# A change to a kernel

A Trainium2 kernel in raw Bass. Each change is traced through the code before it is run; then its result is given, and at the end why.

## The inputs

The reference program's inputs, by name, type and shape:

~~~text
L0_attn_x: float32 [4, 1024, 256]
L0_attn_conv_w: float32 [256, 1, 4]
L0_attn_conv_b: float32 [256]
L0_attn_Win: float32 [256, 80]
L0_attn_b_in: float32 [80]
L0_attn_Wout: float32 [16, 256]
L0_attn_b_out: float32 [256]
L0_attn_A_log: float32 [16]
L0_ffn_gate_w: float32 [8, 256]
L0_ffn_gate_b: float32 [8]
L0_ffn_w1: float32 [8, 256, 1024]
L0_ffn_b1: float32 [8, 1024]
L0_ffn_w2: float32 [8, 1024, 256]
L0_ffn_b2: float32 [8, 256]
L1_attn_a: float32 [64, 64]
L1_attn_b: float32 [64, 64]
L1_attn_c: float32 [64, 64]
L1_ffn_w_gate: float32 [704, 256]
L1_ffn_w_up: float32 [704, 256]
L1_ffn_w_down: float32 [256, 704]
~~~

## The kernel

This version passes the check below. Parts that the changes do not touch are left out, as marked.

~~~python
from contextlib import ExitStack
import concourse.bass as bass
from concourse import mybir
F32 = mybir.dt.float32
I32 = mybir.dt.int32
U32 = mybir.dt.uint32
ALU = mybir.AluOpType
ACT = mybir.ActivationFunctionType
AX_X = mybir.AxisListType.X
P = 128
B, L, D = 4, 1024, 256
TB = L // P
NT = B * TB
KT = D // P
LN_EPS = 1e-5
# ... lines 16 to 21 stand in the diff
SLOT_TILES = 2 * NT + E - 1
TAB = SLOT_TILES + 2
# ... lines 24 to 26 left out
NK, KD = 64, 64
CH = D // NK
UNITS = 2 * NT
# ... lines 30 to 36 stand in the diff
SHIFTS = 3
CARRY = TB - 1
# ... lines 39 to 46 left out
A_EPS = 1e-4
def build(nc, x, conv_w, conv_b, Win, b_in, Wout, b_out, A_log, gate_w, gate_b, w1, b1, w2, b2,
          ka, kb, kc, w_gate, w_up, w_down, out):
    ctx = ExitStack()
    with ctx:
# ... lines 52 to 57 left out
        k_rows = nc.dram_tensor("k_rows", [NK, 2 * P], F32, kind="Internal").ap()
        o_rows = nc.dram_tensor("o_rows", [NK, KD + P], F32, kind="Internal").ap()
        t_rows = nc.dram_tensor("t_rows", [P, NK, P], F32, kind="Internal").ap()
        w_rows = nc.dram_tensor("w_rows", [NK, P, KD], F32, kind="Internal").ap()
        v_rows = nc.dram_tensor("v_rows", [SHIFTS, NK, KD, KD], F32, kind="Internal").ap()
        x_tiles = x.rearrange("b (j p) d -> p (b j) d", p=P)
# ... lines 64 to 72 left out
        W2 = sb("W2", [P, E * HT * D])
        R = sb("R", [P, R_SIZE])
        X = sb("X", [P, NT, D])
        ident = sb("ident", [P, P])
# ... lines 77 to 79 left out
        rstd = sb("rstd", [P, NT])
        minus = sb("minus", [P, NT])
        stats = sb("stats", [P, 4, 6])
        neghalf = sb("neghalf", [P, 4])
        kac = sb("kac", [P, 2, KD])
# ... lines 85 to 91 left out
        def carve(region, at, *shape):
            n = 1
            for s in shape:
                n *= s
            v = region[:, at[0]:at[0] + n]
            at[0] += n
            if len(shape) > 1:
                names = "abcdef"[:len(shape)]
                v = v.rearrange("p (" + " ".join(names) + ") -> p " + " ".join(names),
                                **dict(zip(names, shape)))
            return v
        at = [0]
        Xf = X[:, :, :].rearrange("p i d -> p (i d)")
# ... lines 105 to 109 left out
        wq_w, wq_m = carve(Xf, at, FI), carve(Xf, at, FI)
        kprod = carve(Xf, [at[0] - 2 * FI], 8, KD)
        wq_max = carve(Xf, at, FI // FB)
# ... lines 113 to 120 stand in the diff
        s_na, s_e, s_l, s_dA, s_Ab, s_Q, s_t1, s_t2 = [carve(W2, at, NT, NS) for _ in range(8)]
        at = [0]
        scanA = carve(R, at, L)
        scanC = carve(R, at, L)
        winr = carve(R, at, KT, 5 * NS)
        w48b = carve(R, at, KT, PROJ)
        cw = carve(R, at, KT, TAPS)
        cb = carve(R, at, KT)
        binr = carve(R, at, 5 * NS)
        bin48 = carve(R, at, PROJ)
        alog = carve(R, at, NS)
        a_exp = carve(R, at, NS)
        a_neg = carve(R, at, NS)
        a_small = carve(R, at, NS)
        a_safe = carve(R, at, NS)
        a_inv = carve(R, at, NS)
        a_mask = carve(R, at, NS).bitcast(I32)
        woR = carve(R, at, D)
        gwr = carve(R, at, D)
        gwT = carve(R, at, KT, E)
# ... lines 141 to 147 stand in the diff
        kanorm = carve(R, at, KD)
        kmask = carve(R, at, 1)
        zero_rows = carve(R, at, D)
        before = carve(R, at, P)
# ... lines 152 to 154 left out
        at = [shared]
        r_p, r_t, r_oh1, r_oh2, r_p2, r_M, r_exc, r_slot = [carve(R, at, NT * E) for _ in range(8)]
# ... lines 157 to 176 left out
        T0 = R[:, 0:NK * P].rearrange("p (h n) -> p h n", h=NK)
        at = [0]
        G = carve(W1, at, NK, KD)
        assert at[0] <= W1_CUR
        at = [W1_CUR]
        vw = carve(W1, at, VROWS, KD + 1)
        at = [W1_CUR]
        wgu = [carve(W1, at, FT, D) for _ in range(2)]
        wdn = carve(W1, at, KT, FI)
        Vm = [V_first] + [carve(W1, at, PAIRS, KD) for _ in range(SHIFTS - 1)]
        O = carve(W1, at, PAIRS, P)
        at = [W1_CUR]
# ... lines 189 to 201 left out
        nb3, nb4 = [[carve(W1, at, 1) for _ in range(2)] for _ in range(2)]
        st3, st4 = carve(W1, at, 6), carve(W1, at, 6)
        assert at[0] <= O_AT
# ... lines 205 to 211 stand in the diff
        def bank(k):
            return psum[k // 2][:, k % 2, :]
        S = {}
        def s(name):
            if name not in S:
                S[name] = sem(name)
            return S[name]
        block = ctx.enter_context(nc.Block())
        ACT_CREDITS = ("hT_ready", "hT_ready")
        PE_CREDITS = ("y_done", "y_done", "down_done")
# ... lines 222 to 234 stand in the diff
                sp.dma_start(X[:, 4 * g:4 * g + 4, :], x_tiles[:, 4 * g:4 * g + 4, :]).then_inc(s(f"x_in{g}"), 16)
            sp.dma_start(vw[NK:P, 0, 1:], kb).then_inc(s("late_in"), 16)
# ... lines 237 to 243 stand in the diff
                sp.dma_start(woR[32 * b:32 * b + NS, :], Wout).then_inc(s("wo_in"), 16)
                sp.dma_start(woR[32 * b + NS:32 * b + NS + 1, :],
                             b_out.rearrange("(a n) -> a n", a=1)).then_inc(s("wo_in"), 16)
            sp.wait_ge(s("rows_zero"), 1)
            sp.dma_start(x1_rows[DUMMY:DUMMY + P, 0:D], zero_rows).then_inc(s("x1_stored"), 16)
# ... lines 249 to 257 stand in the diff
            for g in range(NT // 4):
                sp.wait_ge(s("x1_ready"), g + 1)
# ... lines 260 to 266 stand in the diff
            def expert_up(t, k, first=False):
                e = sp.value_load(tile_expert[0:1, bass.ds(t, 1)], min_val=0, max_val=E - 1)
                rows = w1[bass.ds(e, 1)].rearrange("a (k p) n -> p (a k) n", p=P)
# ... lines 270 to 272 left out
            sp.wait_ge(s("experts_ready"), 1)
# ... lines 274 to 286 stand in the diff
                             bass.AP(tensor=o_rows.tensor, offset=(2 * lo + par) * (KD + P) + 1,
                                     ap=[[1, KD], [2 * (KD + P), n], [1, P]])).then_inc(s("operators_in"), 16)
            def load_carry(m, par, lo):
                n = PAIRS // 2
                sp.dma_start(Vm[m][par * KD:(par + 1) * KD, lo:lo + n, :],
# ... lines 292 to 299 stand in the diff
            for t in range(2, SLOT_TILES):
# ... lines 301 to 304 left out
                if t == 20:
                    sp.wait_ge(s("v_step"), 2 * half)
                    store_w(half).then_inc(s("w_stored1"), 16)
                    sp.dma_start(v_rows[0], vw[0:NK, half:P, 1:]).then_inc(s("v_stored0"), 16)
                    sp.wait_ge(s("kk_done"), P // 8)
                    sp.dma_start(k_rows[:, P:2 * P], kk[NK:P, :]).then_inc(s("k_stored"), 16)
                    sp.dma_start(o_rows[:, KD:KD + P], kk[0:NK, :]).then_inc(s("k_stored"), 16)
                if t == 24:
# ... lines 313 to 322 stand in the diff
                    load_out(1, (t - 33) * 4)
                if t == 31:
                    sp.wait_ge(s("v_step"), 4 * half)
                    sp.dma_start(v_rows[1], vw[0:NK, half:P, 1:]).then_inc(s("v_stored1"), 16)
                if 41 <= t < 45:
                    load_carry(0, (t - 41) // 2, (t - 41) % 2 * (PAIRS // 2))
                if t == 50:
                    sp.wait_ge(s("v_step"), 8 * half)
                    sp.dma_start(v_rows[2], vw[0:NK, half:P, 1:]).then_inc(s("v_stored2"), 16)
# ... lines 332 to 342 left out
                    sp.dma_start(wdn, w_down.rearrange("(r p) n -> p r n", p=P)).then_inc(s("wq_in"), 16)
# ... lines 344 to 357 stand in the diff
                sp.dma_start(out_tiles[:, bass.ds(i, 1), :], X[:, bass.ds(i, 1), :]).then_inc(s("stored"), 16)
            sp.wait_ge(s("stored"), 16 * NT)
        @block.gpsimd
# ... lines 361 to 373 stand in the diff
                           allow_small_or_imprecise_dtypes=True).then_inc(s("pool_consts"), 1)
            nc.gpsimd.memset(neghalf[:, :], -0.5).then_inc(s("pool_consts"), 1)
            nc.gpsimd.memset(kones, 1.0).then_inc(s("pool_consts"), 1)
            nc.gpsimd.memset(vw[:, :, 0:1], 0.0).then_inc(s("pool_consts"), 1)
            nc.gpsimd.memset(woR, 0.0).then_inc(s("wo_zero"), 1)
            nc.gpsimd.memset(ABC.rearrange("p a b c d -> p (a b c d)"), 0.0).then_inc(s("pool_step"), 1)
            pool.wait_ge(s("pool_step"), 3)
            nc.gpsimd.memset(ABC[:, 1, :, :, NS:NS + 1], 1.0).then_inc(s("abc_ones"), 1)
            nc.gpsimd.memset(ABC[:, 2, :, :, NS:NS + 1], 1.0).then_inc(s("abc_ones"), 1)
# ... lines 383 to 454 left out
            def link(ins):
                steps["n"] += 1
                ins.then_inc(s("pool_link"), 1)
                pool.wait_ge(s("pool_link"), steps["base"] + steps["n"])
# ... lines 459 to 507 left out
        @block.scalar
# ... lines 509 to 531 stand in the diff
            nc.scalar.activation(s_l, s_e, ACT.Ln, bias=1.0).then_inc(s("soft_log"), 1)
            act.wait_ge(s("dA_ready"), 1)
            nc.scalar.activation(s_Ab, s_dA, ACT.Exp).then_inc(s("Abar_ready"), 1)
# ... lines 535 to 564 stand in the diff
            acts = [u for u in range(UNITS) if LO_OF[u % 8] == "act"]
            for n, u in enumerate(acts):
                if u >= LO_BUFS:
                    act.wait_ge(s("hot_used"), u - LO_BUFS + 1)
                nc.scalar.activation(hot_lo[u % LO_BUFS], iota[:, :], ACT.Square,
                                     bias=r_nlo[:, u % 2, u // 2:u // 2 + 1]).then_inc(s("act_square"), 1)
# ... lines 571 to 618 left out
            for k in range(KT):
# ... lines 620 to 622 left out
                nc.scalar.copy(wdnT[:, 0:FT - 1, k * P:(k + 1) * P], src[:, 0:FT - 1, :])
                nc.scalar.copy(wdnT[0:FLAST, FT - 1, k * P:(k + 1) * P], src[0:FLAST, FT - 1, :]).then_inc(s("wqT_ready"), 1)
            for g in range(NT // 4):
# ... lines 626 to 634 stand in the diff
            def gate_silu(i):
# ... lines 636 to 681 left out
        @block.tensor
# ... lines 683 to 691 stand in the diff
                        pe.wait_ge(s(f"x_in{(b * TB + 2 * jj) // 4}"), 16)
                    n = b * (TB // 2) + jj
                    if n >= 2:
                        pe.wait_ge(s("xT_ready"), n - 1)
                    for k in range(KT):
                        for j in range(2):
                            last = nc.tensor.transpose(bank(jj % 2)[:, 256 * k + P * j:256 * k + P * j + P],
                                                       X[:, b * TB + 2 * jj + j, k * P:(k + 1) * P], ident[:, :])
                    last.then_inc(s("x_transposed"), 1)
            def project(b):
                pe.wait_ge(s("convolved"), b + 1)
                if b == 0:
                    pe.wait_ge(s("w48_ready"), 1)
                if b >= 2:
                    pe.wait_ge(s("proj_read"), b - 1)
# ... lines 707 to 725 stand in the diff
            for kind in range(3):
                for j in range(TB):
                    last = nc.tensor.transpose(bank(2 * kind + j // 4)[:, P * (j % 4):P * (j % 4) + P],
                                               ABC[:, kind, j, :, :].rearrange("p b n -> p (b n)"), ident[:, :])
# ... lines 730 to 736 stand in the diff
                for i in range(4 * g, 4 * g + 4):
                    b, j = i // TB, i % TB
                    last = nc.tensor.matmul(psum[g % 2][:, (i % 4) // 2, 256 * (i % 2):256 * (i % 2) + 256],
# ... lines 740 to 778 stand in the diff
            count = {"pool": 0, "act": 0, "dve": 0}
            for u in range(UNITS):
                lo = LO_OF[u % 8]
                count[lo] += 1
                if lo == "pool":
                    pe.wait_ge(s("pool_lo"), count[lo])
                elif lo == "act":
                    pe.wait_ge(s("act_lo"), count[lo])
# ... lines 787 to 862 left out
            X4 = Xf.rearrange("p (b j d) -> p b j d", b=B, j=TB)
# ... lines 864 to 907 stand in the diff
            pe.wait_ge(s("wqT_ready"), n)
            pe.wait_ge(s("x2_ready"), NT // 4)
            pe.wait_ge(s("x2_ready_too"), NT // 4)
# ... lines 911 to 924 stand in the diff
                if not isinstance(i, int) or i:
# ... lines 926 to 988 left out
        def _(dve):
# ... lines 990 to 992 left out
            def link(ins):
                chain[0] += 1
                ins.then_inc(s(scope["sem"]), 1)
                dve.wait_ge(s(scope["sem"]), scope["base"] + chain[0])
# ... lines 997 to 999 left out
            V.tensor_copy(ksum[:, 3:4], ksum[:, 0:1]).then_inc(s("ksum_ready"), 1)
# ... lines 1001 to 1008 left out
            V.tensor_scalar(w48b[:, :, NS:], w48b[:, :, NS:], 0.5, None, ALU.mult).then_inc(s("w48_ready"), 1)
            link(V.reciprocal(ksum[:, 1:2], ksum[:, 0:1]))
# ... lines 1011 to 1033 stand in the diff
                            last.then_inc(s("tap_added"), 1)
                            if k == KT - 1:
                                dve.wait_ge(s("tap_added"), KT * ((TAPS - 2) * b + tap))
                last.then_inc(s("convolved"), 1)
            def proj_out(b):
                dve.wait_ge(s("proj_done"), b + 1)
# ... lines 1040 to 1049 stand in the diff
            bcA = lambda v: v.unsqueeze(1).broadcast_to([P, NT, NS])
# ... lines 1051 to 1053 left out
            V.tensor_copy(perm(2), tiles(proj[:, :, 2 * NS:])).then_inc(s("abc_ready"), 1)
            dve.wait_ge(s("soft_log"), 1)
            link(V.scalar_tensor_tensor(out=s_t1, in0=delta, scalar=0.0, in1=s_l, op0=ALU.max, op1=ALU.add))
            V.tensor_tensor(s_dA, s_t1, bcA(a_neg), ALU.mult).then_inc(s("dA_ready"), 1)
# ... lines 1058 to 1065 left out
            V.tensor_tensor(perm(1), tiles(s_Q), tiles(proj[:, :, NS:2 * NS]), ALU.mult).then_inc(s("abc_ready"), 1)
            dve.wait_ge(s("scanA_ready"), 2)
            dve.wait_ge(s("abc_transposed"), 4)
            link(V.tensor_tensor_scan(scanC, scanA, psum[1][:, :, :].rearrange("p a n -> p (a n)"), 0.0, ALU.mult, ALU.add))
            dve.wait_ge(s("abc_transposed"), 6)
# ... lines 1071 to 1079 stand in the diff
                link(last)
# ... lines 1081 to 1083 left out
                V.tensor_scalar(ve[:, 4 * g:4 * g + 4], mv[:, 4 * g:4 * g + 4, 1], LN_EPS, None, ALU.add).then_inc(s(done), 1)
            def ln1_in(g):
                dve.wait_ge(s("y1_done"), g + 1)
                xs = X[:, 4 * g:4 * g + 4, :].rearrange("p i d -> p (i d)")
# ... lines 1088 to 1092 left out
                ln1_in(g)
# ... lines 1094 to 1102 stand in the diff
            link(V.tensor_reduce(r_red[:, 1, :], te(r_t), AX_X, ALU.add))
            link(V.reciprocal(r_red[:, 1, :], r_red[:, 1, :]))
            V.tensor_tensor(te(r_p), te(r_t), bt(r_red[:, 1, :]), ALU.mult).then_inc(s("probs_ready"), 1)
# ... lines 1106 to 1188 left out
            def quantize(dst, src, n, w):
# ... lines 1190 to 1201 left out
                link(V.tensor_tensor(ww, ww, mm, ALU.add))
                link(V.tensor_tensor(ww, ww, mm, ALU.subtract))
# ... lines 1204 to 1210 stand in the diff
                    taps(t)
# ... lines 1212 to 1229 left out
            for g in range(NT // 4):
                ln2_in(g)
# ... lines 1232 to 1245 stand in the diff
                return Xf[:, bass.ds(i * D, D)] if not isinstance(i, int) else Xf[:, i * D:(i + 1) * D]
# ... lines 1247 to 1252 left out
            def after(n):
                dve.wait_ge(s(scope["sem"]), scope["base"] + n)
# ... lines 1255 to 1374 left out
~~~

## The check

Each version is built for the chip and then run in the instruction-level simulator with its race detector on. The run must end, and the outputs must be finite and agree with the reference within bounds. A version can fail by a data race, a semaphore race, a deadlock, NaN or inf, wrong values, a read of memory that it has not written, or a refusal by the build. The simulator fills memory that was never written with NaN and refuses most reads of bytes that still belong to an earlier tile. The race detector takes semaphore waits and drains, with what follows from them, as order. Queue order serves between TensorE's matmuls and transposes, except in the row-tile case below; on another engine it does not order a compute instruction's write after an earlier compute instruction's read, whatever the distance. It also counts as data races, when nothing orders them, two engines on one PSUM bank and 32-partition quadrant, reads included; two matmuls from different row tiles of one tiling mode into one bank and quadrant; and two Pool instructions in which different Q7 cores both read or both write the same 16 partitions, the cores being counted from each operand's start partition. A wait on an engine's compute instruction covers its earlier compute instructions. Most reads of SBUF or PSUM bytes last written under another tensor's name are refused, padding included.

## Change 1, to the kernel above

~~~diff
--- before.py
+++ after.py
@@ -16,6 +16,7 @@
 NS = 16
 TAPS = 4
 PROJ = 3 * NS
+XC = 3
 E = 8
 H = 1024
 HT = H // P
@@ -30,7 +31,7 @@
 LO_BUFS = 32
 LO_OF = ("pool", "act", "dve", "dve", "pool", "act", "dve", "dve")
 PAIRS = NK // 2
-QUAD = 4
+QUAD = 8
 BATCHES = PAIRS // QUAD
 VROWS = P
 VLAST = 511
@@ -113,8 +114,8 @@
         wq_scale, wq_inv = [kk[:, k * (FI // FB):(k + 1) * (FI // FB)] for k in range(2)]
         assert at[0] <= NT * D
         at = [0]
-        xT = carve(W2, at, 2, KT, L + 4)
-        xc = carve(W2, at, 2, KT, L)
+        xT = carve(W2, at, B, KT, L + 4)
+        xc = carve(W2, at, XC, KT, L)
         proj = carve(W2, at, NT, PROJ)
         assert at[0] <= E * HT * D
         at = [0]
@@ -141,7 +142,8 @@
         gbr = carve(R, at, E)
         b1r = carve(R, at, P)
         x1T = carve(R, at, 4, KT, P)
-        lgT = [scanA[:, 0:4 * P], scanA[:, 4 * P:]]
+        woT = scanA[:, 0:KT * P].rearrange("p (k n) -> p k n", k=KT)
+        woG, gsum = winr[:, 0, 0:E], winr[:, 1, 0:E]
         kar = carve(R, at, KD)
         ksum = carve(R, at, 8)
         kones = carve(R, at, P)
@@ -205,7 +207,7 @@
         at = [0]
         wguT = [carve(W2, at, KT, FI) for _ in range(2)]
         wdnT = carve(W2, at, FT, D)
-        carried = [[carve(W2, at, QUAD, B, CARRY, CH) for _ in range(2)] for _ in range(SHIFTS + 1)]
+        carried = [[carve(W2, at, 2, QUAD // 2, B, CARRY, CH) for _ in range(2)] for _ in range(SHIFTS + 1)]
         assert at[0] <= E * HT * D
         psum = [ctx.enter_context(nc.psum_tensor(f"bank{k}", [P, 2, 512], F32)) for k in range(4)]
         w1_cur = [W1[:, k * KT * H:(k + 1) * KT * H].rearrange("p (k n) -> p k n", k=KT) for k in range(2)]
@@ -222,13 +224,14 @@
         DVE_CREDITS = ("y_biased", "v_step")
         @block.sync
         def _(sp):
+            sp.dma_start(X[:, 0:4, :], x_tiles[:, 0:4, :]).then_inc(s("x_in0"), 16)
             sp.dma_start(cw, conv_w.rearrange("(k p) o t -> p k (o t)", p=P)).then_inc(s("consts_in"), 16)
             sp.dma_start(cb, conv_b.rearrange("(k p) -> p k", p=P), allow_slow_non_contiguous=True).then_inc(s("consts_in"), 16)
-            sp.dma_start(X[:, 0:4, :], x_tiles[:, 0:4, :]).then_inc(s("x_in0"), 16)
             for k in range(KT):
                 sp.dma_start(winr[:, k, :], Win[k * P:(k + 1) * P, :]).then_inc(s("consts_in"), 16)
             sp.dma_start(binr, b_in.rearrange("(a n) -> a n", a=1).broadcast_to([P, 5 * NS])).then_inc(s("consts_in"), 16)
             sp.dma_start(alog, A_log.rearrange("(a n) -> a n", a=1).broadcast_to([P, NS])).then_inc(s("consts_in"), 16)
+            sp.dma_start(gwr[0:E, :], gate_w).then_inc(s("gw_in"), 16)
             for k in range(2):
                 sp.dma_start(kar[k * NK:(k + 1) * NK, :], ka).then_inc(s("consts_in"), 16)
             for g in range(1, NT // 4):
@@ -237,7 +240,6 @@
             for k in range(2):
                 sp.dma_start(kac[k * NK:(k + 1) * NK, 1, :], kc).then_inc(s("late_in"), 16)
             sp.dma_start(gbr, gate_b.rearrange("(a n) -> a n", a=1).broadcast_to([P, E])).then_inc(s("late_in"), 16)
-            sp.dma_start(gwr[0:E, :], gate_w).then_inc(s("late_in"), 16)
             sp.dma_start(b1r[0:E * HT, :], b1.rearrange("e (q p) -> (e q) p", p=P)).then_inc(s("late_in"), 16)
             sp.wait_ge(s("wo_zero"), 1)
             for b in range(B):
@@ -249,9 +251,10 @@
             sp.dma_start(x1_rows[DUMMY:DUMMY + P, D:D + E], zero_rows[:, 0:E]).then_inc(s("x1_stored"), 16)
             sp.dma_start(x2_rows[DUMMY:DUMMY + P, :], zero_rows).then_inc(s("x1_stored"), 16)
             sp.dma_start(k_rows[:, 0:P], zero_rows[0:NK, 0:P]).then_inc(s("k_stored"), 16)
-            sp.wait_ge(s("late_in"), 16 * 6)
+            sp.wait_ge(s("late_in"), 16 * 5)
             sp.dma_start(o_rows[:, 0:KD], kac[0:NK, 1, :]).then_inc(s("k_stored"), 16)
             sp.wait_ge(s("abc_ready"), 3)
+            sp.wait_ge(s("logits_x"), B)
             for e in range(E):
                 sp.dma_start(W2[:, e * HT * D:(e + 1) * HT * D].rearrange("p (k n) -> p k n", k=HT),
                              w2[e].rearrange("(k p) n -> p k n", p=P)).then_inc(s("w2_in"), 16)
@@ -260,7 +263,6 @@
                 sp.dma_start(x1_tiles[:, 4 * g:4 * g + 4, :], X[:, 4 * g:4 * g + 4, :]).then_inc(s("x1_stored"), 16)
                 sp.dma_start(x2_tiles[:, 4 * g:4 * g + 4, :], X[:, 4 * g:4 * g + 4, :]).then_inc(s("x1_stored"), 16)
             sp.wait_ge(s("x1_stored"), 16 * (3 + 2 * (NT // 4)))
-            sp.wait_ge(s("x1_transposed"), NT // 4)
             sp.dma_start(B2, b2.rearrange("(a e) n -> a (e n)", a=1).broadcast_to([P, E * D])).then_inc(s("b2_in"), 16)
             sp.wait_ge(s("probs_ready"), 1)
             sp.dma_start(p1_tiles, r_p.rearrange("p (t e) -> p t e", e=E), allow_slow_non_contiguous=True).then_inc(s("p1_stored"), 16)
@@ -274,13 +276,13 @@
             for t in range(2):
                 expert_up(t, t, first=True)
             def turn_direct(n):
-                sp.dma_start(t_rows[:, 8 * n:8 * n + 8, :].rearrange("p h n -> h p n"),
-                             bass.AP(tensor=k_rows.tensor, offset=8 * n * 2 * P + P, ap=[[2 * P, 8], [-1, P], [1, P]])
+                sp.dma_start(t_rows[:, 2 * QUAD * n:2 * QUAD * (n + 1), :].rearrange("p h n -> h p n"),
+                             bass.AP(tensor=k_rows.tensor, offset=2 * QUAD * n * 2 * P + P, ap=[[2 * P, 2 * QUAD], [-1, P], [1, P]])
                              ).then_inc(s(f"t_stored{n}"), 16)
             half = VROWS // 2
             def load_direct(n):
                 sp.wait_ge(s(f"t_stored{n}"), 16)
-                sp.dma_start(T0[:, 8 * n:8 * n + 8, :], t_rows[:, 8 * n:8 * n + 8, :]).then_inc(s("operators_in"), 16)
+                sp.dma_start(T0[:, 2 * QUAD * n:2 * QUAD * (n + 1), :], t_rows[:, 2 * QUAD * n:2 * QUAD * (n + 1), :]).then_inc(s("operators_in"), 16)
             def load_out(par, lo):
                 n = PAIRS // 2
                 sp.dma_start(O[par * KD:(par + 1) * KD, lo:lo + n, :],
@@ -292,8 +294,8 @@
                              bass.AP(tensor=v_rows.tensor, offset=(m * NK + 2 * lo + par) * KD * KD,
                                      ap=[[KD, KD], [2 * KD * KD, n], [1, KD]])).then_inc(s("operators_in"), 16)
             def load_in(n):
-                sp.dma_start(G[:, 8 * n:8 * n + 8, :],
-                             w_rows[8 * n:8 * n + 8, :, :].rearrange("h t p -> t h p")).then_inc(s(f"g_in{n}"), 16)
+                sp.dma_start(G[:, 2 * QUAD * n:2 * QUAD * (n + 1), :],
+                             w_rows[2 * QUAD * n:2 * QUAD * (n + 1), :, :].rearrange("h t p -> t h p")).then_inc(s(f"g_in{n}"), 16)
             def store_w(lo):
                 return sp.dma_start(bass.AP(tensor=w_rows.tensor, offset=(P - 1 - lo) * KD,
                                             ap=[[P * KD, NK], [-KD, half], [1, KD]]), vw[NK:P, lo:lo + half, 1:])
@@ -313,10 +315,10 @@
                     sp.wait_ge(s("p1_stored"), 16)
                     sp.wait_ge(s("k_stored"), 16 * 4)
                     sp.wait_ge(s("v_stored0"), 16)
-                if 24 <= t < 40 and t % 2 == 0:
-                    turn_direct((t - 24) // 2)
-                if 26 <= t < 42 and t % 2 == 0:
-                    load_direct((t - 26) // 2)
+                if 24 <= t < 40 and t % 4 == 0:
+                    turn_direct((t - 24) // 4)
+                if 26 <= t < 42 and t % 4 == 2:
+                    load_direct((t - 26) // 4)
                 if t in (25, 29):
                     load_out(0, (t - 25) * 4)
                 if t in (33, 37):
@@ -344,14 +346,13 @@
                 if 56 <= t < 64:
                     load_carry(1 + (t - 56) // 4, (t - 56) // 2 % 2, (t - 56) % 2 * (PAIRS // 2))
             sp.wait_ge(s("h_done"), 2 * SLOT_TILES)
-            for n in range(2):
-                load_in(n)
+            load_in(0)
             sp.wait_ge(s("wq_ready"), 2 * FT + 2 * KT)
             sp.wait_ge(s("scattered0"), 16 * (SLOT_TILES // 2 + 1))
             sp.wait_ge(s("scattered1"), 16 * (SLOT_TILES // 2))
             for g in range(NT // 4):
                 sp.dma_start(X[:, 4 * g:4 * g + 4, :], x2_tiles[:, 4 * g:4 * g + 4, :]).then_inc(s(f"x_in{g}"), 16)
-            for n in range(2, BATCHES):
+            for n in range(1, BATCHES):
                 load_in(n)
             with sp.Fori(0, NT) as i:
                 sp.wait_ge(s("rows_done"), i + 1)
@@ -361,13 +362,14 @@
         def _(pool):
             pool.sem_inc(s("y_free"), 2)
             nc.gpsimd.memset(ident[:, :], 0.0).then_inc(s("pool_step"), 1)
+            pool.wait_ge(s("pool_step"), 1)
+            nc.gpsimd.affine_select(out=ident[:, :], in_=ident[:, :], compare_op=ALU.not_equal, fill=1.0, base=0,
+                                    pattern=[[-1, P]], channel_multiplier=1).then_inc(s("ident_ready"), 1)
             nc.gpsimd.memset(before, 1.0).then_inc(s("pool_step"), 1)
             nc.gpsimd.memset(xT[:, :, :, 0:1], 0.0).then_inc(s("padded"), 1)
             nc.gpsimd.memset(xT[:, :, :, L + 1:L + 4], 0.0).then_inc(s("padded"), 1)
             nc.gpsimd.memset(xc[:, :, :, L - 1:L], 0.0).then_inc(s("padded"), 1)
             pool.wait_ge(s("pool_step"), 2)
-            nc.gpsimd.affine_select(out=ident[:, :], in_=ident[:, :], compare_op=ALU.not_equal, fill=1.0, base=0,
-                                    pattern=[[-1, P]], channel_multiplier=1).then_inc(s("pool_consts"), 1)
             nc.gpsimd.affine_select(out=before, in_=before, compare_op=ALU.is_gt, fill=0.0, base=0,
                                     pattern=[[1, P]], channel_multiplier=-1).then_inc(s("pool_consts"), 1)
             nc.gpsimd.iota(iota[:, :], pattern=[[1, P]], base=0, channel_multiplier=0,
@@ -509,23 +511,24 @@
         def _(act):
             for name in ACT_CREDITS:
                 act.sem_inc(s(name), 1)
-            act.wait_ge(s("consts_in"), 16 * 8)
-            nc.scalar.activation(a_exp, alog, ACT.Exp).then_inc(s("a_exp"), 1)
-            act.wait_ge(s("padded"), 3)
             for b in range(B):
-                m = b % 2
-                if b >= 2:
-                    act.wait_ge(s("convolved"), b - 1)
                 for jj in range(TB // 2):
                     act.wait_ge(s("x_transposed"), b * (TB // 2) + jj + 1)
-                    nc.scalar.copy(xT[:, m, :, 1 + 256 * jj:257 + 256 * jj],
+                    nc.scalar.copy(xT[:, b, :, 1 + 256 * jj:257 + 256 * jj],
                                    bank(jj % 2).rearrange("p (k n) -> p k n", k=KT)).then_inc(s("xT_ready"), 1)
+                if b == 0:
+                    act.wait_ge(s("consts_in"), 16 * 8)
+                    act.wait_ge(s("padded"), 3)
                 act.wait_ge(s("xT_ready"), (b + 1) * (TB // 2))
-                if b >= 2:
-                    act.wait_ge(s("proj_done"), b - 1)
+                if b >= XC:
+                    act.wait_ge(s("proj_done"), b - XC + 1)
                 for k in range(KT):
-                    nc.scalar.activation(xc[:, m, k, 0:L - 1], xT[:, m, k, 0:L - 1], ACT.Identity, bias=cb[:, k:k + 1],
+                    nc.scalar.activation(xc[:, b % XC, k, 0:L - 1], xT[:, b, k, 0:L - 1], ACT.Identity, bias=cb[:, k:k + 1],
                                          scale=cw[:, k, 0:1]).then_inc(s("first_tap"), 1)
+                if b == 0:
+                    nc.scalar.activation(a_exp, alog, ACT.Exp).then_inc(s("a_exp"), 1)
+            act.wait_ge(s("wo_turned"), 1)
+            nc.scalar.copy(woT.rearrange("p k n -> p (k n)"), bank(3)[:, 0:KT * P]).then_inc(s("woT_ready"), 1)
             act.wait_ge(s("soft_arg"), 1)
             nc.scalar.activation(s_e, s_na, ACT.Exp).then_inc(s("act_step"), 1)
             act.wait_ge(s("act_step"), 1)
@@ -535,30 +538,14 @@
             for k in range(2):
                 act.wait_ge(s("abc_transposed"), k + 1)
                 nc.scalar.copy(scanA[:, 512 * k:512 * k + 512], bank(k)).then_inc(s("scanA_ready"), 1)
-            def logits_out(g):
-                act.wait_ge(s("logits_turned"), g + 1)
-                if g >= 2:
-                    act.wait_ge(s("logits_done"), g - 1)
-                nc.scalar.copy(lgT[g % 2][0:E, :], bank(7)[0:E, :]).then_inc(s("lgT_ready"), 1)
             def ln_apply(g, root, done, n=4):
                 act.wait_ge(s(root), g + 1)
                 for j in range(4 * g, 4 * g + n):
                     last = nc.scalar.activation(X[:, j, :], X[:, j, :], ACT.Identity, bias=minus[:, j:j + 1],
                                                 scale=rstd[:, j:j + 1])
                 last.then_inc(s(done), 1)
-            def x1_out(g):
-                act.wait_ge(s("x1_transposed"), g + 1)
-                if g:
-                    act.wait_ge(s("logits_turned"), g)
-                nc.scalar.copy(x1T.rearrange("p i k n -> p (i k n)"),
-                               psum[2][:, :, :].rearrange("p a n -> p (a n)")).then_inc(s("x1T_ready"), 1)
-            for g in range(NT // 4 + 2):
-                if g < NT // 4:
-                    ln_apply(g, "ln1_root", "x1_ready")
-                if g >= 1 and g < NT // 4 + 1:
-                    x1_out(g - 1)
-                if g >= 2:
-                    logits_out(g - 2)
+            for g in range(NT // 4):
+                ln_apply(g, "ln1_root", "x1_ready")
             act.wait_ge(s("centered"), 1)
             nc.scalar.activation(r_t, r_p, ACT.Exp).then_inc(s("route_exp"), 1)
             act.wait_ge(s("places_ready"), 1)
@@ -626,9 +613,12 @@
                 ln_apply(g, "ln2_root", "x2_ready", 3)
             for n in range(BATCHES):
                 for m in range(SHIFTS + 1):
-                    act.wait_ge(s("state_done"), (SHIFTS + 1) * n + m + 1)
-                    nc.scalar.copy(carried[m][n % 2].rearrange("p q b j c -> p (q b j c)"),
-                                   bank(n % 2)[:, 0:QUAD * B * CARRY * CH]).then_inc(s("state_read"), 1)
+                    if m == 0:
+                        act.wait_ge(s("state_entered"), n + 1)
+                    else:
+                        act.wait_ge(s("state_done"), SHIFTS * n + m)
+                    nc.scalar.copy(carried[m][n % 2].rearrange("p a q b j c -> p a (q b j c)"),
+                                   psum[n % 2][:, :, 0:QUAD // 2 * B * CARRY * CH]).then_inc(s("state_read"), 1)
             def x_evac(i, k):
                 act.wait_ge(s("qx_transposed"), i + 1)
                 nc.scalar.copy(qxT[k].rearrange("p k n -> p (k n)"), bank(7)[:, D:2 * D]).then_inc(s("qxT_ready"), 1)
@@ -683,9 +673,7 @@
         def _(pe):
             for name in PE_CREDITS:
                 pe.sem_inc(s(name), 1)
-            pe.wait_ge(s("pool_consts"), 6)
-            pe.wait_ge(s("ksum_ready"), 1)
-            nc.tensor.matmul(bank(6)[:, 0:1], kones[0:NK, :], ksum[0:NK, 3:4], start=True, stop=True).then_inc(s("kmean_done"), 1)
+            pe.wait_ge(s("ident_ready"), 1)
             def x_turned(b):
                 for jj in range(TB // 2):
                     if jj % 2 == 0:
@@ -707,19 +695,53 @@
                 for j in range(TB):
                     for k in range(KT):
                         last = nc.tensor.matmul(bank(4 + b % 2)[:, PROJ * j:PROJ * (j + 1)],
-                                                xc[:, b % 2, k, P * j:P * (j + 1)], w48b[:, k, :],
+                                                xc[:, b % XC, k, P * j:P * (j + 1)], w48b[:, k, :],
                                                 start=(k == 0), stop=(k == KT - 1))
                 last.then_inc(s("proj_done"), 1)
             x_turned(0)
-            for b in range(1, B):
-                x_turned(b)
-                project(b - 1)
-            project(B - 1)
-            pe.wait_ge(s("late_in"), 16 * 6)
-            for k in range(KT):
-                last = nc.tensor.transpose(bank(6)[:, k * E:(k + 1) * E], gwr[0:E, k * P:(k + 1) * P], ident[0:E, 0:E])
-            last = nc.tensor.transpose(bank(7)[:, 0:E * HT], b1r[0:E * HT, :], ident[0:E * HT, 0:E * HT])
-            last.then_inc(s("gwT_done"), 1)
+            pe.wait_ge(s("pool_consts"), 5)
+            pe.wait_ge(s("ksum_ready"), 1)
+            nc.tensor.matmul(bank(2)[:, 0:1], kones[0:NK, :], ksum[0:NK, 3:4], start=True, stop=True).then_inc(s("kmean_done"), 1)
+            def gate_turned():
+                pe.wait_ge(s("gw_in"), 16)
+                for k in range(KT):
+                    last = nc.tensor.transpose(bank(7)[:, P + k * E:P + (k + 1) * E], gwr[0:E, k * P:(k + 1) * P], ident[0:E, 0:E])
+                last.then_inc(s("gwT_done"), 1)
+            def logits_in(b):
+                pe.wait_ge(s("xT_ready"), (b + 1) * (TB // 2))
+                pe.wait_ge(s("gwT_ready"), 1)
+                for j in range(TB):
+                    i = b * TB + j
+                    for k in range(KT):
+                        last = nc.tensor.matmul(bank(6)[:, E * i:E * (i + 1)], xT[:, b, k, 1 + P * j:1 + P * (j + 1)],
+                                                gwT[:, k, :], start=(i == 0 and k == 0), stop=False, skip_group_check=True)
+                last.then_inc(s("logits_x"), 1)
+            def out_turned():
+                pe.wait_ge(s("wo_in"), 16 * 2 * B)
+                for k in range(KT):
+                    last = nc.tensor.transpose(bank(3)[:, k * P:(k + 1) * P], woR[:, k * P:(k + 1) * P], ident[:, :])
+                last.then_inc(s("wo_turned"), 1)
+            gate_turned()
+            x_turned(1)
+            x_turned(2)
+            logits_in(0)
+            project(0)
+            x_turned(3)
+            logits_in(1)
+            project(1)
+            out_turned()
+            project(2)
+            logits_in(2)
+            project(3)
+            logits_in(3)
+            pe.wait_ge(s("late_in"), 16 * 5)
+            nc.tensor.transpose(bank(7)[:, 0:E * HT], b1r[0:E * HT, :], ident[0:E * HT, 0:E * HT])
+            pe.wait_ge(s("woT_ready"), 1)
+            for at_, left in ((E * HT, woT), (E * HT + E, None)):
+                for k in range(KT):
+                    last = nc.tensor.matmul(bank(7)[:, at_:at_ + E], kones if left is None else left[:, k, :], gwT[:, k, :],
+                                            start=(k == 0), stop=(k == KT - 1), skip_group_check=True)
+            last.then_inc(s("woG_done"), 1)
             pe.wait_ge(s("abc_ones"), 2)
             pe.wait_ge(s("abc_ready"), 3)
             pe.wait_ge(s("proj_read"), B)
@@ -730,7 +752,6 @@
                     if j % 4 == 3:
                         last.then_inc(s("abc_transposed"), 1)
             pe.wait_ge(s("scanC_ready"), 2)
-            pe.wait_ge(s("wo_in"), 16 * 2 * B)
             def out_rows(g):
                 if g >= 2:
                     pe.wait_ge(s("y1_read"), g - 1)
@@ -740,39 +761,20 @@
                                             scanC[32 * b:32 * b + NS + 1, P * j:P * (j + 1)],
                                             woR[32 * b:32 * b + NS + 1, :], start=True, stop=True)
                 last.then_inc(s("y1_done"), 1)
-            def gate_rows(g):
-                pe.wait_ge(s("x1_ready"), g + 1)
+            def logits(g):
                 if g:
-                    pe.wait_ge(s("x1T_ready"), g)
-                for i in range(4):
-                    for k in range(KT):
-                        last = nc.tensor.transpose(psum[2][:, i // 2, 256 * (i % 2) + P * k:256 * (i % 2) + P * k + P],
-                                                   X[:, 4 * g + i, P * k:P * (k + 1)], ident[:, :])
-                last.then_inc(s("x1_transposed"), 1)
-            def logits(g):
-                pe.wait_ge(s("x1T_ready"), g + 1)
-                if g:
-                    pe.wait_ge(s("lgT_ready"), g)
-                for k in range(KT):
-                    last = nc.tensor.matmul(bank(7)[0:E, :].rearrange("p (i n) -> p i n", i=4), gwT[:, k, :],
-                                            x1T[:, :, k, :], start=(k == 0), stop=(k == KT - 1))
-                last.then_inc(s("logits_turned"), 1)
-            def logits_back(g):
-                pe.wait_ge(s("lgT_ready"), g + 1)
-                for i in range(4):
-                    last = nc.tensor.transpose(bank(6)[:, E * (4 * g + i):E * (4 * g + i + 1)],
-                                               lgT[g % 2][0:E, P * i:P * (i + 1)], ident[0:E, 0:E])
+                    pe.wait_ge(s("logits_done"), g)
+                for i in range(4 * g, 4 * g + 4):
+                    b, j = i // TB, i % TB
+                    last = nc.tensor.matmul(bank(6)[:, E * i:E * (i + 1)], scanC[32 * b:32 * b + NS + 1, P * j:P * (j + 1)],
+                                            woG[32 * b:32 * b + NS + 1, :], start=False, stop=True, skip_group_check=True)
                 last.then_inc(s("logits_done"), 1)
-            pe.wait_ge(s("gwT_ready"), 1)
-            for g in range(NT // 4 + 4):
-                if g < NT // 4:
-                    out_rows(g)
-                if 2 <= g < NT // 4 + 2:
-                    gate_rows(g - 2)
-                if 3 <= g < NT // 4 + 3:
-                    logits(g - 3)
-                if g >= 4:
-                    logits_back(g - 4)
+            out_rows(0)
+            pe.wait_ge(s("woG_ready"), 1)
+            for g in range(NT // 4):
+                if g + 1 < NT // 4:
+                    out_rows(g + 1)
+                logits(g)
             pe.wait_ge(s("picked"), 1)
             nc.tensor.matmul(bank(0)[:, 0:NT * E], before, r_M, start=True, stop=True).then_inc(s("ranks_done"), 1)
             nc.tensor.matmul(bank(1)[:, 0:NT * E], r_ones, r_M, start=True, stop=True).then_inc(s("ranks_done"), 1)
@@ -864,44 +866,48 @@
             def channels(n, q, par):
                 h = (n * QUAD + q) * 2 + par
                 return h, X4[:, :, :, h * CH:(h + 1) * CH]
-            def state(n):
-                return bank(n % 2)[:, 0:QUAD * B * CARRY * CH].rearrange("p (q b j c) -> p q b j c", q=QUAD, b=B, j=CARRY)
-            def rows_out(n, par):
-                return bank(2 + 2 * (n % 2) + par).rearrange("p (b j q c) -> p b j q c", b=B, j=TB, q=QUAD)
+            def state(n, q):
+                a, r = q // (QUAD // 2), q % (QUAD // 2)
+                return psum[n % 2][:, a, r * B * CARRY * CH:(r + 1) * B * CARRY * CH].rearrange(
+                    "p (b j c) -> p b j c", b=B, j=CARRY)
+            def held(m, n, q):
+                return carried[m][n % 2][:, q // (QUAD // 2), q % (QUAD // 2), :, :, :]
+            def rows_out(par, q):
+                return psum[2 + par][:, q // (QUAD // 2), :].rearrange(
+                    "p (b j q c) -> p b j q c", b=B, j=TB, q=QUAD // 2)[:, :, :, q % (QUAD // 2), :]
             def enter(n):
                 pe.wait_ge(s(f"g_in{n}"), 16)
                 for q in range(QUAD):
                     for par in range(2):
                         h, xs = channels(n, q, par)
-                        last = nc.tensor.matmul(state(n)[par * KD:(par + 1) * KD, q, :, :, :], G[:, h, :],
-                                                xs[:, :, 0:CARRY, :], start=(q == 0), stop=False, skip_group_check=True)
-                last.then_inc(s("state_done"), 1)
+                        last = nc.tensor.matmul(state(n, q)[par * KD:(par + 1) * KD], G[:, h, :], xs[:, :, 0:CARRY, :],
+                                                start=(q % (QUAD // 2) == 0), stop=False, skip_group_check=True)
+                last.then_inc(s("state_entered"), 1)
             def carry(n, m):
                 d = 1 << m
                 pe.wait_ge(s("state_read"), (SHIFTS + 1) * n + m + 1)
                 for q in range(QUAD):
                     for par in range(2):
                         ps = slice(par * KD, (par + 1) * KD)
-                        last = nc.tensor.matmul(state(n)[ps, q, :, d:CARRY, :], Vm[m][ps, n * QUAD + q, :],
-                                                carried[m][n % 2][ps, q, :, 0:CARRY - d, :],
+                        last = nc.tensor.matmul(state(n, q)[ps, :, d:CARRY, :], Vm[m][ps, n * QUAD + q, :],
+                                                held(m, n, q)[ps, :, 0:CARRY - d, :],
                                                 start=False, stop=(m == SHIFTS - 1), skip_group_check=True)
                 last.then_inc(s("state_done"), 1)
-            def direct(n, lo):
-                if lo == 0 and n >= 2:
-                    pe.wait_ge(s("conv_read"), 2 * (n - 1))
-                for q in range(lo, lo + QUAD // 2):
+            def direct(n):
+                if n:
+                    pe.wait_ge(s("conv_read"), 4 * n)
+                for q in range(QUAD):
                     for par in range(2):
                         h, xs = channels(n, q, par)
-                        nc.tensor.matmul(rows_out(n, par)[:, :, :, q, :], T0[:, h, :], xs,
-                                         start=(q == 0), stop=False, skip_group_check=True)
+                        nc.tensor.matmul(rows_out(par, q), T0[:, h, :], xs,
+                                         start=(q % (QUAD // 2) == 0), stop=False, skip_group_check=True)
             def leave(n):
                 pe.wait_ge(s("state_read"), (SHIFTS + 1) * (n + 1))
                 for q in range(QUAD):
                     for par in range(2):
                         ps = slice(par * KD, (par + 1) * KD)
-                        last = nc.tensor.matmul(rows_out(n, par)[:, :, 1:TB, q, :], O[ps, n * QUAD + q, :],
-                                                carried[SHIFTS][n % 2][ps, q, :, :, :],
-                                                start=False, stop=True, skip_group_check=True)
+                        last = nc.tensor.matmul(rows_out(par, q)[:, :, 1:TB, :], O[ps, n * QUAD + q, :],
+                                                held(SHIFTS, n, q)[ps], start=False, stop=True, skip_group_check=True)
                 last.then_inc(s("conv_done"), 1)
             pe.wait_ge(s("operators_in"), 16 * (BATCHES + 4 + 4 * SHIFTS))
             pe.wait_ge(s("xgT_ready"), SLOT_TILES + 1)
@@ -911,14 +917,13 @@
             enter(0)
             for b in range(BATCHES):
                 carry(b, 0)
-                direct(b, 0)
-                carry(b, 1)
                 if b:
                     leave(b - 1)
-                carry(b, 2)
+                carry(b, 1)
                 if b + 1 < BATCHES:
                     enter(b + 1)
-                direct(b, QUAD // 2)
+                carry(b, 2)
+                direct(b)
             leave(BATCHES - 1)
             def qx_cols(i, k):
                 pe.wait_ge(s("qx_ready"), i + 1)
@@ -1011,23 +1016,12 @@
             V.tensor_scalar(kanorm, kar, ksum[:, 1:2], None, ALU.mult)
             a_1, c_1 = kac[:, 0, :], kac[:, 1, :]
             link(V.tensor_copy(a_1, kar))
-            dve.wait_ge(s("kmean_done"), 1)
-            link(V.tensor_scalar(kmask.bitcast(I32), bank(6)[:, 0:1], 1.0 / NK, 1e-4, ALU.mult, ALU.is_gt))
-            link(V.copy_predicated(a_1, kmask.bitcast(I32).broadcast_to([P, KD]), kanorm))
-            link(V.tensor_copy(vw[0:NK, 0, 1:], kac[0:NK, 0, :]))
-            dve.wait_ge(s("pool_consts"), 6)
-            dve.wait_ge(s("a_exp"), 1)
-            V.tensor_scalar(a_neg, a_exp, -1.0, None, ALU.mult)
-            V.tensor_scalar(a_small, a_exp, A_EPS, None, ALU.is_lt)
-            link(V.tensor_scalar(a_mask, a_exp, A_EPS, None, ALU.is_lt))
-            link(V.tensor_tensor(a_safe, a_neg, a_small, ALU.subtract))
-            link(V.reciprocal(a_inv, a_safe))
             def convolve(b):
-                m = b % 2
+                m = b % XC
                 dve.wait_ge(s("first_tap"), KT * (b + 1))
                 for tap in range(1, TAPS):
                     for k in range(KT):
-                        last = V.scalar_tensor_tensor(out=xc[:, m, k, 0:L - 1], in0=xT[:, m, k, tap:tap + L - 1],
+                        last = V.scalar_tensor_tensor(out=xc[:, m, k, 0:L - 1], in0=xT[:, b, k, tap:tap + L - 1],
                                                       scalar=cw[:, k, tap:tap + 1], in1=xc[:, m, k, 0:L - 1],
                                                       op0=ALU.mult, op1=ALU.add)
                         if tap < TAPS - 1:
@@ -1040,10 +1034,26 @@
                 V.tensor_tensor(proj[:, b * TB:(b + 1) * TB, :], bank(4 + b % 2)[:, 0:TB * PROJ].rearrange("p (j n) -> p j n", n=PROJ),
                                 bin48.unsqueeze(1).broadcast_to([P, TB, PROJ]), ALU.add).then_inc(s("proj_read"), 1)
             convolve(0)
-            for b in range(1, B):
+            dve.wait_ge(s("gwT_done"), 1)
+            V.tensor_copy(gwT.rearrange("p k n -> p (k n)"), bank(7)[:, P:P + KT * E]).then_inc(s("gwT_ready"), 1)
+            for b in range(1, XC):
                 convolve(b)
-                proj_out(b - 1)
-            proj_out(B - 1)
+            proj_out(0)
+            convolve(3)
+            proj_out(1)
+            dve.wait_ge(s("kmean_done"), 1)
+            link(V.tensor_scalar(kmask.bitcast(I32), bank(2)[:, 0:1], 1.0 / NK, 1e-4, ALU.mult, ALU.is_gt))
+            link(V.copy_predicated(a_1, kmask.bitcast(I32).broadcast_to([P, KD]), kanorm))
+            link(V.tensor_copy(vw[0:NK, 0, 1:], kac[0:NK, 0, :]))
+            dve.wait_ge(s("pool_consts"), 5)
+            dve.wait_ge(s("a_exp"), 1)
+            V.tensor_scalar(a_neg, a_exp, -1.0, None, ALU.mult)
+            V.tensor_scalar(a_small, a_exp, A_EPS, None, ALU.is_lt)
+            link(V.tensor_scalar(a_mask, a_exp, A_EPS, None, ALU.is_lt))
+            link(V.tensor_tensor(a_safe, a_neg, a_small, ALU.subtract))
+            link(V.reciprocal(a_inv, a_safe))
+            proj_out(2)
+            proj_out(3)
             dve.wait_ge(s("proj_read"), B)
             delta = proj[:, :, 0:NS]
             dve.wait_ge(s("abc_ones"), 2)
@@ -1071,9 +1081,10 @@
             for k in range(2):
                 V.tensor_tensor(scanC[:, 512 * k:512 * k + 512], scanC[:, 512 * k:512 * k + 512], bank(4 + k),
                                 ALU.mult).then_inc(s("scanC_ready"), 1)
-            dve.wait_ge(s("gwT_done"), 1)
+            dve.wait_ge(s("woG_done"), 1)
             V.tensor_copy(b1T[:, :], bank(7)[:, 0:E * HT])
-            V.tensor_copy(gwT.rearrange("p k n -> p (k n)"), bank(6)[:, 0:KT * E]).then_inc(s("gwT_ready"), 1)
+            V.tensor_copy(woG, bank(7)[:, E * HT:E * HT + E])
+            V.tensor_copy(gsum, bank(7)[:, E * HT + E:E * HT + 2 * E]).then_inc(s("woG_ready"), 1)
             def ln_var(g, done):
                 for j in range(4):
                     last = V.bn_stats(stats[:, j, :], X[:, 4 * g + j, :])
@@ -1094,9 +1105,14 @@
             te = lambda v: v.rearrange("p (t e) -> p t e", e=E)
             bt = lambda v: v.unsqueeze(2).broadcast_to([P, NT, E])
             be = lambda v: v.unsqueeze(1).broadcast_to([P, NT, E])
+            dve.wait_ge(s("ln1_root"), NT // 4)
+            dve.wait_ge(s("late_in"), 16 * 5)
+            dve.wait_ge(s("route_consts"), 5)
+            link(V.tensor_tensor(te(r_t), be(gsum), bt(minus[:, :]), ALU.mult))
+            V.tensor_tensor(te(r_t), te(r_t), be(gbr), ALU.add)
             dve.wait_ge(s("logits_done"), NT // 4)
-            dve.wait_ge(s("route_consts"), 5)
-            link(V.tensor_tensor(te(r_p), te(bank(6)[:, 0:NT * E]), be(gbr), ALU.add))
+            link(V.tensor_tensor(te(r_p), te(bank(6)[:, 0:NT * E]), bt(rstd[:, :]), ALU.mult))
+            link(V.tensor_tensor(r_p, r_p, r_t, ALU.add))
             link(V.tensor_reduce(r_red[:, 0, :], te(r_p), AX_X, ALU.max))
             V.tensor_tensor(te(r_p), te(r_p), bt(r_red[:, 0, :]), ALU.subtract).then_inc(s("centered"), 1)
             dve.wait_ge(s("route_exp"), 1)
@@ -1204,7 +1220,7 @@
                 return V.tensor_tensor(blocks(dst), blocks(ww), each(q_scale), ALU.mult)
             prep = [(wgu[m][0:(P if r < FT - 1 else FLAST), r, :], P if r < FT - 1 else FLAST, D)
                     for m in range(2) for r in range(FT)] + [(wdn[:, k, FHALF * a:FHALF * (a + 1)], P, FHALF) for k in range(KT) for a in range(2)]
-            dve.wait_ge(s("late_in"), 16 * 6)
+            dve.wait_ge(s("late_in"), 16 * 5)
             for t in range(SLOT_TILES):
                 if t < 16:
                     v_steps(8 * t, 8 * t + 8)
@@ -1232,14 +1248,15 @@
                 if g:
                     ln2_apply(g - 1)
             ln2_apply(NT // 4 - 1)
-            xs = Xf.rearrange("p (i n q r c) -> p n r i q c", i=NT, n=BATCHES, q=QUAD, r=2)
+            xs = Xf.rearrange("p (i n a q r c) -> p n r a i q c", i=NT, n=BATCHES, a=2, r=2, c=CH)
             for n in range(BATCHES):
                 dve.wait_ge(s("conv_done"), n + 1)
-                for par in range(2):
-                    V.tensor_tensor(xs[:, n, par], xs[:, n, par],
-                                    bank(2 + 2 * (n % 2) + par).rearrange("p (i q c) -> p i q c", i=NT, q=QUAD), ALU.add
-                                    ).then_inc(s("conv_read"), 1)
-            dve.wait_ge(s("conv_read"), 2 * BATCHES)
+                for a in range(2):
+                    for par in range(2):
+                        V.tensor_tensor(xs[:, n, par, a], xs[:, n, par, a],
+                                        psum[2 + par][:, a, :].rearrange("p (i q c) -> p i q c", i=NT, c=CH), ALU.add
+                                        ).then_inc(s("conv_read"), 1)
+            dve.wait_ge(s("conv_read"), 4 * BATCHES)
             scope["sem"], chain[0] = "tile_step", 0
             STEPS_Q = 16
             def rows(i):
~~~

### Trace

1. Hunks in order.
   - Constants: `XC = 3`; `QUAD` goes from 4 to 8, so `BATCHES` is 4.
   - Layout: `xT` gets four buffers and `xc` three. `woT` is laid over `scanA`, `woG` and `gsum` over `winr`, and `carried` doubles.
   - SP: X goes first, `gw_in` is split from `late_in` (6 to 5), a `logits_x` wait is added, the `x1_transposed` wait goes, and operator DMAs move 16 heads each.
   - Pool: `ident_ready` is split off and `pool_consts` goes from 6 to 5.
   - ACT: new convolution loop, a `woT` copy, no logits or x1T copies, and state copies over two banks.
   - PE: kmean moves to bank 2, gate transposes and woG to bank 7, logits build in bank 6. States use `psum[n % 2]`, rows `psum[2 + par]`.
   - DVE: kmean work moves later, gate copies change, routing applies `rstd` and `minus`, and the conv add is split by `a`.

2. Space in W2. `xT` is 4·2·1028 = 8224, `xc` 3·2·1024 = 6144, `proj` 32·48 = 1536: 15904 columns against `E * HT * D` = 16384. One `carried` buffer is 2·4·4·7·4 = 896, eight make 7168. `FI` is defined in left-out lines, so the full sum with `wguT` cannot be formed.

3. Counts. `pool_consts` is now raised by `before`, iota, `neghalf`, `kones` and the `vw` memset: 5, as awaited. `late_in` has kb, kc twice, gbr and b1r: 5. `consts_in` has cw, cb, winr twice, binr, alog and kar twice: 8. `pool_step` reaches 1 for ident, 2 for before, 3 with ABC. Left-out lines could still wait on old counts or on removed names such as `x1T_ready`; nothing printed does.

4. Could the front end deadlock? PE turns batches 0, 1 and 2 needing only X and ACT copies. `logits_in(0)` needs `gwT_ready`, which DVE gives after `convolve(0)`, which needs only ACT at b = 0. ACT at b = 3 copies xT before waiting for `proj_done` 1, so `x_turned(3)` never depends on that wait. `project(2)` needs `proj_read` 1, and DVE reaches `proj_out(0)` after `convolve(2)`. `project(3)` needs `proj_read` 2 and `convolved` 4, both given without it. `out_turned` waits for 8 `wo_in` DMAs, dependent only on Pool's `wo_zero`. No cycle appears.

5. Reuse of xc and xT. Batch 3 takes `xc[0]`; its first write waits for `proj_done >= 1`, and `project(0)` itself waited for `convolved` 1, so both earlier users are finished. The eight `s_*` buffers cover W2 0:4096, that is xT batches 0 and 1 (0:4112). Do they overwrite data that `logits_in` still reads? DVE waits for `proj_read` B, hence for `project(3)`, issued after `logits_in(0)`, `(1)` and `(2)`; a wait on that PE instruction covers them. Batch 3 lies above 4096. The w2 DMA adds `sp.wait_ge(s("logits_x"), B)`, protecting all of xT.

6. Small PSUM results. kmean in bank 2 is read before `proj_out(2)`, and the ABC transposes into bank 2 wait for `proj_read` B. `woT` goes through bank 3; PE waits for `woT_ready` before anything reuses it. In bank 7, gate transposes fill 128:144, which DVE reads before `gwT_ready`; b1's transpose comes later and fills 0:64. The woG and gsum groups fill 64:72 and 72:80 one after another. The second start clears bits but not the finished first group's data, as the Trainium skill's PSUM page states.

7. SBUF aliases. `woT` in scanA is read before the ABC transposes; ACT rewrites scanA only after `abc_transposed`. DVE writes woG and gsum into winr. Its earlier w48 reads precede `link(V.reciprocal(...))`, whose wait orders them against this later write. PE waits for `woG_ready`, and the last of those copies carries it. `woR` is zeroed first, so transposing all 128 rows reads no unwritten byte.

8. Logits accumulation. Only i = 0, k = 0 starts, clearing bank 6 over all four quadrants. Other columns overwrite on their first touch and accumulate afterwards. No printed PE instruction writes bank 6 in between: ABC uses banks 0 to 5, out_rows 0 to 3. Is there a row-tile conflict? `logits(g)` reads 17 rows at 32b into all quadrants of bank 6, with b changing at g = 2, 4 and 6. The line `pe.wait_ge(s("logits_done"), g)` makes each group wait for its predecessor. The full-array x matmuls are behind `woG_ready`. At g = 7 the wait is for 7 and is reachable.

9. Arithmetic. The normalized row is x1·rstd + minus, so its gate product is rstd·(x1·gw) + minus·sum(gw) + gate_b. Bank 6 holds x·gw plus scanC·(Wout·gw), with b_out's row included. gsum is the ones matrix times gwT. DVE waits for `ln1_root` 8, `late_in` and `logits_done` 8. The first r_t product is linked before its in-place add, and the link on r_p covers that add before `r_p + r_t`. The shared R region's start is left out, so what lies under r_t before it cannot be checked.

10. Operator loads. turn_direct runs at t = 24, 28, 32, 36 and load_direct at 26, 30, 34, 38, both n = 0 to 3. `operators_in` expects 16·(4 + 4 + 12), matching 4 direct, 4 out and 12 carry loads. G takes n = 0 early and 1 to 3 later; its first 16 heads occupy the same 1024 columns as the former two loads.

11. State loop. Each half holds 4·4·7·4 = 448 of 512 columns, starting at q = 0 and 4. par selects different quadrants. At n = 0, ACT m = 0 waits for `state_entered` 1 and m = 1, 2, 3 for `state_done` 1, 2, 3. At n = 3 they want 4, then 10, 11, 12; PE produces exactly 12. `enter(b+1)` follows `leave(b-1)`, which waited for `state_read` 4b, so both the PSUM pair and the alternating carried buffers are free.

12. Row loop. Each bank receives 4·8·4·4 = 512 columns, and the two K = 64 row tiles of leave write different banks through par. `direct(n)` waits for `conv_read` 4n, namely 0 (none), 4, 8, 12. DVE makes four increments per batch. `leave(n-1)` precedes `direct(n)`, so the wait is reachable. The X slice order n, a, q, r, c matches `h = (n*QUAD+q)*2+par`. DVE updates only channels of a finished batch.

13. Do banks 6 and 7 carry old readers into `direct(0)`, or new ones out? Going in, PE waits for `x2_ready` and `wqT_ready`, behind the expert scatters and weight evacuations. Going out, `qx_cols` waits for `qx_ready`, printed only as a wait; DVE starts the row phase after `conv_read` 16.

14. No fault is found. The riskiest new access is the logits accumulation in bank 6 from four row tiles, closed by the `logits_done` wait in `logits(g)`. Remaining risk sits in hidden waits, the hidden region starts and routing near-ties. The forecast is a pass.

Verdict before the run: it passes the check (chance of passing: 82 in 100).

### Result

The version passed the check.

## Why change 1 passed

A near version failed with a data race:

~~~text
PsumBankConflict: PSUM bank conflict (core 0): PE WRITE(bank3) and the earlier PE WRITE(bank3) both use PSUM bank 6, partitions 0-31, and nothing orders them: the earlier instruction is PE instruction #246 and engine PE is only synchronized with PE instructions through #234. PSUM collision: two Tensor Engine matmuls from different row tiles (stationary operands at SBUF partitions 0 and 32, tiling mode 32x128) write the same PSUM bank quadrant (partitions 0-127 and 0-127) without ordering. The PE array runs different row tiles of one tiling mode concurrently; on trn2 this is NRT error 1004 (PSUM_COLLISION) at 4 or more fp32 columns per matmul and silently wrong sums at 1-2 columns.
[cut]
~~~

From that version to this one:

~~~diff
--- before.py
+++ after.py
@@ -763,4 +763,6 @@
                 last.then_inc(s("y1_done"), 1)
             def logits(g):
+                if g:
+                    pe.wait_ge(s("logits_done"), g)
                 for i in range(4 * g, 4 * g + 4):
                     b, j = i // TB, i % TB
~~~

The easiest break is bank 6. `logits(g)` accumulates there with `scanC[32 * b:32 * b + NS + 1, ...]` as stationary operand: 17 rows starting at partition 0, 32, 64 or 96. Since `b = i // TB` and a group holds four tiles, the row tile changes at g = 2, 4 and 6, while every output covers all 128 partitions of bank 6.

PE queue order does not serve across row tiles of one tiling mode that write one PSUM bank and quadrant. The check and the message state this, and the Trainium skill's PSUM page reports error 1004 or silently wrong sums for it. The passing version has `pe.wait_ge(s("logits_done"), g)`, so each group starts after the previous one completed.

The near version lacks only that wait. Its order is `out_rows(1)`, `logits(0)`, `out_rows(2)`, `logits(1)`, `out_rows(3)`, `logits(2)`. The last PE completion known at `logits(2)` comes through `y1_read` 2, hence `out_rows(1)`. Three groups of four matmuls follow it, exactly the 12 instructions #235 to #246. The earlier instruction is thus the last of `logits(1)`, at partition 0, against `logits(2)` at partition 32, as the message's operands say. `y1_read` lags too far to order them.

On a chip. No chip run of this version is shown, and a pass in the simulator leaves that open.

The trace in hindsight. The forecast was right. Step 8 decided it: it asked about the row tiles, found the changes at g = 2, 4 and 6, and named the closing wait.

Step 4 is false in "PE turns batches 0, 1 and 2 needing only X and ACT copies". Before `x_turned(1)` PE also waits for `pool_consts` 5, `ksum_ready` 1 and `gw_in` 16. None of these depends on the later turns in the printed lines, so the absence of a cycle stands.

Steps 2, 3, 9 and 13 leaned on left-out lines: the value of `FI`, hidden waits, the start of the shared R region, and the early users of banks 6 and 7. The passing run settles those doubts for the checker.

To carry over. When matmuls of one tiling mode that accumulate into one PSUM bank and quadrant take stationary rows from different 32-partition starts, find the completion wait or drain between groups at each change of row tile, and count which earlier PE instruction any existing wait really covers.
